# A change to a kernel

A Trainium2 kernel in Tile for eight cores. Each change is traced through the code before it is run; then its result is given, and at the end why.

## The inputs

From the reference program:

~~~python
kernel_name = 'mk_hybrid_d1_jaxref_r4_33d7ad'
~~~

The reference program's inputs, by name, type and shape, before any split over the cores:

~~~text
L0_attn_a_x: bfloat16 [8, 1024, 256]
L0_attn_a_wq: bfloat16 [256, 256]
L0_attn_a_bq: bfloat16 [256]
L0_attn_a_wk: bfloat16 [256, 256]
L0_attn_a_bk: bfloat16 [256]
L0_attn_a_wv: bfloat16 [256, 256]
L0_attn_a_bv: bfloat16 [256]
L0_attn_a_wo: bfloat16 [256, 256]
L0_attn_a_bo: bfloat16 [256]
L0_attn_a_w3d: bfloat16 [3, 256]
L0_attn_a_b3d: bfloat16 [3]
L0_attn_b_Wkqv: bfloat16 [16, 256, 48]
L0_attn_b_bkqv: bfloat16 [16, 48]
L0_ffn_W_r: bfloat16 [256, 256]
L0_ffn_W_k: bfloat16 [256, 256]
L0_ffn_W_v: bfloat16 [256, 256]
L0_ffn_mu_r: bfloat16 [256]
L0_ffn_mu_k: bfloat16 [256]
~~~

## The kernel

This version passes the check below.

~~~python
import concourse.bass as bass
import concourse.tile as tile
from concourse import mybir
F = mybir.ActivationFunctionType
A = mybir.AluOpType
AX = mybir.AxisListType
f32 = mybir.dt.float32
bf = mybir.dt.bfloat16
GROUPS = [list(range(8))]
EPS = 1e-5
def input_shard_spec():
    return {"L0_attn_a_x": (("core_a", "core_b", "hbm"), None, None)}
class K:
    def __init__(self, tc, ins, outs):
        self.tc, self.nc, self.ins, self.outs = tc, tc.nc, ins, outs
    def dep(self, later, earlier, why="order"):
        self.tc.add_manual_dep(
            later.ins, earlier.ins.name,
            mybir.DependencyInfo(mybir.DependencyClass.NoSync, mybir.DependencyReason.DATA),
            reason=why)
    def cp(self, eng, out, in_):
        return self.nc.scalar.copy(out, in_) if eng == "a" else self.nc.vector.tensor_copy(out, in_)
    def load(self):
        nc, c, ins = self.nc, self.c, self.ins
        x = ins["L0_attn_a_x"].rearrange("o (t p) d -> p (o t) d", p=128)
        self.x1 = c.tile([128, 8, 256], bf, name="x1")
        for b in range(4):
            nc.sync.dma_start(out=self.x1[:, 2 * b:2 * b + 2, :], in_=x[:, 2 * b:2 * b + 2, :])
        self.w3 = c.tile([3, 256], bf, name="w3")
        nc.scalar.dma_start(out=self.w3[:], in_=ins["L0_attn_a_w3d"][:, :])
        self.nat, self.cols = {}, {}
        def nat(n, key):
            t = c.tile([128, 2, 256], bf, name="nat_" + n)
            nc.scalar.dma_start(out=t[:], in_=ins[key].rearrange("(c p) d -> p c d", p=128))
            self.nat[n] = t
        def col(n, key):
            t = c.tile([128, 2], bf, name="col_" + n)
            nc.sync.dma_start(out=t[:], in_=ins[key].rearrange("(c p) -> p c", p=128))
            self.cols[n] = t
        nat("wo", "L0_attn_a_wo")
        nat("wv", "L0_attn_a_wv")
        col("bv", "L0_attn_a_bv")
        self.bo = c.tile([1, 256], bf, name="bo")
        nc.sync.dma_start(out=self.bo[:], in_=ins["L0_attn_a_bo"].rearrange("(o d) -> o d", o=1))
        col("muk", "L0_ffn_mu_k")
        col("mur", "L0_ffn_mu_r")
        nat("wk", "L0_ffn_W_k")
        nat("wr", "L0_ffn_W_r")
        nat("wz", "L0_ffn_W_v")
        self.bk = c.tile([1, 16, 48], bf, name="bk")
        nc.sync.dma_start(out=self.bk[:], in_=ins["L0_attn_b_bkqv"].rearrange("(o h) f -> o h f", o=1))
        self.wq_nat = c.tile([128, 2, 16, 48], bf, name="wq_nat")
        wsrc = ins["L0_attn_b_Wkqv"].rearrange("h (c p) f -> p c h f", p=128)
        for cc in range(2):
            nc.sync.dma_start(out=self.wq_nat[:, cc], in_=wsrc[:, cc])
    def consts(self):
        nc, c = self.nc, self.c
        nc.scalar.preload_act_table_set("sqrt_and_others")
        idt = c.tile([128, 128], bf, name="idt")
        nc.vector.memset(idt[:], 1.0)
        nc.gpsimd.affine_select(idt[:], idt[:], pattern=[[1, 128]], compare_op=A.is_equal, fill=0.0,
                                base=0, channel_multiplier=-1)
        self.idt = idt
        self.mhalf = c.tile([128, 8], f32, name="mhalf")
        nc.vector.memset(self.mhalf[:], -0.5)
        self.RQ = c.tile([128, 8, 18], bf, name="RQ")
        self.RK = c.tile([128, 8, 18], bf, name="RK")
        nc.vector.memset(self.RQ[:], 1.0)
        nc.vector.memset(self.RK[:], 1.0)
        self.Vp = c.tile([128, 8, 257], bf, name="Vp")
        nc.vector.memset(self.Vp[:, :, 256:257], 1.0)
    def consts_late(self):
        nc, c = self.nc, self.c
        self.e0 = c.tile([128, 128], bf, name="e0")
        nc.gpsimd.memset(self.e0[:], 0.0)
        nc.gpsimd.memset(self.e0[0:1, :], 1.0)
        self.xnT = []
        for l in range(2):
            t = c.tile([128, 2, 1026], bf, name=f"xnT_f{l}")
            nc.gpsimd.memset(t[:, :, 0:2], 0.0)
            self.xnT.append(t)
        self.V = c.tile([128, 8, 16, 32], bf, name="V")
        nc.gpsimd.memset(self.V[:, :, :, 16:32], 1.0)
    def transposed(self, name):
        nc = self.nc
        src = self.nat[name]
        p = self.pm.tile([128, 2, 256], bf, tag="m", name="wT_ps")
        for dc in range(2):
            for cc in range(2):
                nc.tensor.transpose(p[:, cc, dc * 128:dc * 128 + 128], src[:, dc, cc * 128:cc * 128 + 128], self.idt[:])
        return p
    def weights_a(self):
        nc, c = self.nc, self.c
        p = self.pm.tile([128, 2, 4], bf, tag="m", name="w3_ps")
        for cc in range(2):
            nc.tensor.transpose(p[:, cc, 0:3], self.w3[:, cc * 128:cc * 128 + 128], self.idt[0:3, 0:3])
        self.w3T = c.tile([128, 2, 3], bf, name="w3T")
        nc.vector.tensor_copy(self.w3T[:], p[:, :, 0:3])
    def weights_vo1(self):
        nc, c = self.nc, self.c
        p = self.transposed("wo")
        self.woT = c.tile([128, 2, 256], bf, name="woT")
        nc.scalar.copy(self.woT[:], p[:])
    def weights_vo2(self):
        nc, c = self.nc, self.c
        woT = self.woT
        p = self.pm.tile([128, 2, 256], f32, tag="m", name="wvo_ps")
        for cc in range(2):
            for ec in range(2):
                nc.tensor.matmul(p[:, cc, :], lhsT=self.nat["wv"][:, ec, cc * 128:cc * 128 + 128], rhs=woT[:, ec, :],
                                 start=ec == 0, stop=ec == 1)
        self.wvo = c.tile([128, 2, 256], bf, name="wvo")
        nc.scalar.copy(self.wvo[:], p[:])
        pb = self.pm.tile([1, 256], f32, tag="m", name="ba_ps")
        for ec in range(2):
            nc.tensor.matmul(pb[:], lhsT=self.cols["bv"][:, ec:ec + 1], rhs=woT[:, ec, :], start=ec == 0, stop=False)
        nc.tensor.matmul(pb[:], lhsT=self.idt[0:1, 0:1], rhs=self.bo[:], start=False, stop=True)
        self.ba = c.tile([128, 256], bf, name="ba")
        nc.gpsimd.memset(self.ba[:], 0.0)
        nc.scalar.copy(self.ba[0:1, :], pb[:])
    def weights_ffn1(self, k):
        nc, c = self.nc, self.c
        n, mu = (("wk", "muk"), ("wr", "mur"))[k]
        m32 = c.tile([128, 2, 2], f32, name="mu_" + n)
        nc.gpsimd.tensor_copy(m32[:, 0, :], self.cols[mu][:])
        nc.gpsimd.tensor_scalar(m32[:, 1, :], self.cols[mu][:], -1.0, 1.0, A.mult, A.add)
        p = self.transposed(n)
        w = c.tile([128, 2, 2, 256], bf, name="fw_" + n)
        for s in range(2):
            for cc in range(2):
                nc.scalar.activation(w[:, s, cc, :], p[:, cc, :], F.Copy, scale=m32[:, s, cc:cc + 1])
        self.fw[n] = w
    def weights_ffn2(self):
        nc, c = self.nc, self.c
        p = self.transposed("wz")
        w = c.tile([128, 2, 256], bf, name="fw_wz")
        nc.scalar.activation(w[:], p[:], F.Copy, scale=0.5)
        self.fw["wz"] = w
    def weights_qkv(self):
        nc, c = self.nc, self.c
        self.wv_ = c.tile([128, 3, 2, 256], bf, name="wkqv")
        for f in range(2):
            for g in range(2):
                for cc in range(2):
                    nc.gpsimd.tensor_copy(
                        self.wv_[:, f, cc, 128 * g:128 * g + 128].rearrange("p (r e f) -> p r e f", r=4, e=2),
                        self.wq_nat[:, cc].rearrange("p (r g e) f -> p r g e f", g=2, e=2)[:, :, g, :, 16 * f:16 * f + 16])
        for cc in range(2):
            nc.gpsimd.tensor_copy(self.wv_[:, 2, cc].rearrange("p (h f) -> p h f", f=16), self.wq_nat[:, cc, :, 32:48])
        self.bV = c.tile([128, 256], bf, name="bV")
        nc.gpsimd.memset(self.bV[:], 0.0)
        nc.gpsimd.tensor_copy(self.bV[0:1].rearrange("p (h f) -> p h f", f=16), self.bk[:, :, 32:48])
        bq = c.tile([1, 256], bf, name="bq")
        for g in range(2):
            nc.gpsimd.tensor_copy(bq[:, 128 * g:128 * g + 128].rearrange("p (r e f) -> p r e f", r=4, e=2),
                                  self.bk[:].rearrange("p (r g e) f -> p r g e f", g=2, e=2)[:, :, g, :, 16:32])
        ind = c.tile([128, 8], bf, name="ind")
        nc.gpsimd.memset(ind[:], 0.25)
        nc.gpsimd.affine_select(ind[:], ind[:], pattern=[[-16, 8]], compare_op=A.is_ge, fill=0.0, base=0,
                                channel_multiplier=1)
        nc.gpsimd.affine_select(ind[:], ind[:], pattern=[[16, 8]], compare_op=A.is_ge, fill=0.0, base=15,
                                channel_multiplier=-1)
        self.mq = c.tile([128, 2], f32, name="mq")
        nc.vector.reduce_sum(self.mq[:], ind[:].rearrange("p (r e) -> p e r", e=2), axis=AX.X)
        pb = self.pm.tile([128, 2], f32, tag="m", name="bq_ps")
        for g in range(2):
            nc.tensor.matmul(pb[:, g:g + 1], lhsT=bq[:, 128 * g:128 * g + 128], rhs=self.e0[0:1, 0:1], start=True, stop=True)
        self.bQ = c.tile([128, 2, 2], f32, name="bQ")
        nc.vector.tensor_tensor(self.bQ[:], pb[:, :, None].broadcast_to([128, 2, 2]),
                                self.mq[:, None, :].broadcast_to([128, 2, 2]), A.mult)
    def stats(self, x, nt, tag=""):
        nc, w = self.nc, self.w
        st = w.tile([128, 2, 6], f32, tag="st" + tag, name="st")
        mv = w.tile([128, 2, 2], f32, tag="mv" + tag, name="mv")
        rs = w.tile([128, 2], f32, tag="rs" + tag, name="rs")
        ve = w.tile([128, 2], f32, tag="ve" + tag, name="ve")
        for t in range(nt):
            nc.vector.bn_stats(st[:, t, :], x[t])
        for t in range(nt):
            nc.vector.bn_aggr(mv[:, t, :], st[:, t, :])
        nc.vector.tensor_scalar(ve[:, 0:nt], mv[:, 0:nt, 1], EPS, None, A.add)
        nc.gpsimd.tensor_tensor(rs[:, 0:nt], ve[:, 0:nt], self.mhalf[:, 0:nt], A.pow)
        return mv, rs
    def normT(self, x, nt, dst, ms, evac="d", tag="m"):
        nc, w = self.nc, self.w
        mv, rs = ms
        p = self.pm.tile([128, 2, 256], bf, tag="m", name="lnT_ps")
        for t in range(nt):
            xn = w.tile([128, 256], bf, tag="xn", name="xn")
            nc.vector.tensor_scalar(xn[:], x[t], mv[:, t, 0:1], rs[:, t:t + 1], A.subtract, A.mult)
            for cc in range(2):
                nc.tensor.transpose(p[:, cc, t * 128:t * 128 + 128], xn[:, cc * 128:cc * 128 + 128], self.idt[:])
        self.cp(evac, dst, p[:, :, 0:nt * 128])
    def ln(self, x, nt, dst, evac="d"):
        self.normT(x, nt, dst, self.stats(x, nt), evac)
    def pos(self):
        nc, w = self.nc, self.w
        nt = 8
        p = self.pm.tile([128, nt, 3], f32, tag="m", name="pos_ps")
        for t in range(nt):
            for cc in range(2):
                a = 128 * t
                nc.tensor.matmul(p[:, t, :], lhsT=self.aT[:, cc, a:a + 128], rhs=self.w3T[:, cc], start=cc == 0, stop=cc == 1)
        Q, R = self.RQ, self.RK
        Qv = Q[:, :, 0:12].rearrange("p t (a b j) -> p t a b j", a=2, b=2)
        Rv = R[:, :, 0:12].rearrange("p t (a b j) -> p t b a j", a=2, b=2)
        pb = p[:, :, None, :].broadcast_to([128, nt, 2, 3])
        pt = w.tile([128, nt, 3], f32, tag="ptl", name="ptl")
        pq = w.tile([128, nt, 3], f32, tag="pq", name="pq")
        sv = w.tile([128, nt, 1], f32, tag="sv", name="sv")
        sr = w.tile([128, nt, 1], f32, tag="sr", name="sr")
        nc.vector.tensor_copy(Qv[:, :, 0], pb)
        nc.vector.tensor_tensor(Qv[:, :, 1], pb, Qv[:, :, 0], A.subtract)
        nc.vector.tensor_tensor(pt[:], Qv[:, :, 0, 0], Qv[:, :, 1, 0], A.add)
        nc.vector.tensor_scalar(Rv[:, :, 0], Qv[:, :, 0], -2.0, None, A.mult)
        nc.vector.tensor_tensor(pq[:], pt[:], pt[:], A.mult)
        nc.vector.tensor_scalar(Rv[:, :, 1], Qv[:, :, 1], -2.0, None, A.mult)
        nc.vector.reduce_sum(sv[:], pq[:], axis=AX.X)
        nc.vector.tensor_copy(Q[:, :, 12:13], sv[:])
        nc.vector.tensor_tensor(sr[:], sv[:], Q[:, :, 12:13], A.subtract)
        nc.vector.tensor_copy(Q[:, :, 13:14], sr[:])
        nc.vector.tensor_tensor(Q[:, :, 14:15], sr[:], Q[:, :, 13:14], A.subtract)
        nc.vector.tensor_copy(R[:, :, 15:18], Q[:, :, 12:15])
    def posT(self, b):
        nc = self.nc
        ps = self.pm.tile([18, 2, 256], bf, tag="m", name="posT_ps")
        for t in range(2):
            i = 2 * b + t
            nc.tensor.transpose(ps[:, 0, 128 * t:128 * t + 128], self.RQ[:, i], self.idt[:])
            nc.tensor.transpose(ps[:, 1, 128 * t:128 * t + 128], self.RK[:, i], self.idt[:])
        self.cp("d" if b % 2 == 0 else "a", self.RT[:, :, 256 * b:256 * b + 256], ps[:])
    def g_vproj(self, b, e):
        nc = self.nc
        p = self.pm.tile([128, 2, 256], f32, tag="m", name="vp_ps")
        for t in range(2):
            for cc in range(2):
                nc.tensor.matmul(p[:, t, :], lhsT=self.aT[:, cc, 256 * b + 128 * t:256 * b + 128 * t + 128],
                                 rhs=self.wvo[:, cc, :], start=cc == 0, stop=False)
            nc.tensor.matmul(p[:, t, :], lhsT=self.e0[:], rhs=self.ba[:], start=False, stop=True)
            yield 768, 0
        self.cp(e, self.Vp[:, 2 * b:2 * b + 2, 0:256], p[:])
    def dist(self, b):
        nc, w = self.nc, self.w
        n = 512 * b + 384
        d = self.c.tile([128, n], f32, name=f"dist{b}")
        out = []
        blocks = [(j, 256 * b, 256, 256 * j) for j in range(2 * b + 1)] + [(2 * b + 1, 256 * b + 128, 128, 256 * (2 * b + 1))]
        for lo in range(0, n, 1024):
            hi = min(n, lo + 1024)
            s = self.sq[:, 1024 * (len(self.sqn) % 2):1024 * (len(self.sqn) % 2) + 1024]
            self.sqn.append(0)
            for (j, q0, nq, off) in blocks:
                if lo <= off < hi:
                    nc.tensor.matmul(s[:, off - lo:off - lo + nq], lhsT=self.RT[:, 1, 128 * j:128 * j + 128],
                                     rhs=self.RT[:, 0, q0:q0 + nq], start=True, stop=True)
            nc.vector.tensor_scalar(d[:, lo:hi], s[:, 0:hi - lo], 0.0, None, A.max)
            out.append(nc.scalar.activation(d[:, lo:hi], d[:, lo:hi], F.Sqrt))
        self.d[b] = d
        return out
    def expa(self, b):
        nc = self.nc
        n = 512 * b + 384
        P = self.c.tile([128, n], bf, name=f"Pa{b}")
        out = [nc.scalar.activation(P[:], self.d[b][:], F.Exp, scale=-0.25)]
        for t in range(2):
            off = 256 * (2 * b) if t == 0 else 256 * (2 * b + 1)
            nc.gpsimd.affine_select(P[:, off:off + 128], P[:, off:off + 128], pattern=[[1, 128]], compare_op=A.is_ge,
                                    fill=0.0, base=0, channel_multiplier=-1)
        self.Pa[b] = P
        return out
    def g_ava(self, b):
        nc, w = self.nc, self.w
        P = self.Pa[b]
        mvs = self.lnbufs(2)
        for t in range(2):
            i = 2 * b + t
            o = self.pm.tile([128, 257], f32, tag="m", name="oa_ps")
            for j in range(i + 1):
                off = 256 * j + 128 * t if j <= 2 * b else 256 * j
                nc.tensor.matmul(o[:], lhsT=P[:, off:off + 128], rhs=self.Vp[:, j, :], start=j == 0, stop=j == i)
                if j % 3 == 2 and j < i:
                    yield 768, 0
            yield 257 * (i % 3 + 1), 0
            rd = w.tile([128, 1], f32, tag="rd", name="rd")
            nc.vector.reciprocal(rd[:], o[:, 256:257])
            nc.vector.scalar_tensor_tensor(self.x2[:, i, :], o[:, 0:256], rd[:], self.x1[:, i, :], A.mult, A.add)
    def lnbufs(self, nt):
        return None
    def g_ln(self, x, nt, dst, e):
        ms = self.stats(x, nt)
        yield 0, 2600 if nt == 2 else 1900
        nc, w = self.nc, self.w
        mv, rs = ms
        p = self.pm.tile([128, 2, 256], bf, tag="m", name="lnT_ps")
        xns = []
        for t in range(nt):
            xn = w.tile([128, 256], bf, tag="xn", name="xn")
            nc.vector.tensor_scalar(xn[:], x[t], mv[:, t, 0:1], rs[:, t:t + 1], A.subtract, A.mult)
            xns.append(xn)
        yield 0, 300
        for t in range(nt):
            for cc in range(2):
                nc.tensor.transpose(p[:, cc, t * 128:t * 128 + 128], xns[t][:, cc * 128:cc * 128 + 128], self.idt[:])
        yield 256 * nt, 0
        self.cp(e, dst, p[:, :, 0:nt * 128])
        yield 0, 700
    def g_ffn(self, l, xin, xout, i0, nt, e):
        nc, w = self.nc, self.w
        T = self.xnT[l]
        n = nt * 128
        t0 = 2 + 128 * i0
        yield from self.g_ln([xin[:, i0 + t, :] for t in range(nt)], nt, T[:, :, t0:t0 + n], e)
        pk = self.pm.tile([128, 2, 256], f32, tag="m", name="k_ps")
        q = 0
        for m in range(2):
            for s in range(2):
                for cc in range(2):
                    nc.tensor.matmul(pk[:, m, 0:n], lhsT=self.fw["wk"][:, s, cc, 128 * m:128 * m + 128],
                                     rhs=T[:, cc, t0 - s:t0 - s + n], start=(s == 0 and cc == 0), stop=(s == 1 and cc == 1))
                    q += n
                    if q >= 768:
                        yield q, 0
                        q = 0
        kr = w.tile([128, 2, n], bf, tag="kr", name="kr")
        if e == "a":
            nc.scalar.activation(kr[:], pk[:, :, 0:n], F.Relu)
        else:
            nc.vector.tensor_scalar(kr[:], pk[:, :, 0:n], 0.0, None, A.max)
        k2 = w.tile([128, 2, n], bf, tag="k2", name="k2")
        nc.vector.tensor_tensor(k2[:], kr[:], kr[:], A.mult)
        pr = self.pm.tile([128, 2, 256], f32, tag="m", name="r_ps")
        for t in range(nt):
            for s in range(2):
                for cc in range(2):
                    a = t0 - s + 128 * t
                    nc.tensor.matmul(pr[:, t, :], lhsT=T[:, cc, a:a + 128], rhs=self.fw["wr"][:, s, cc, :],
                                     start=(s == 0 and cc == 0), stop=(s == 1 and cc == 1))
                    q += 256
                    if q >= 768:
                        yield q, 0
                        q = 0
        if q:
            yield q, 0
        th = w.tile([128, nt, 256], bf, tag="th", name="th")
        act = nc.scalar.activation(th[:], pr[:, 0:nt, :], F.Tanh, scale=0.5)
        if l == 0:
            self.later.append(act)
        pv = self.pm.tile([128, 2, 256], f32, tag="m", name="v_ps")
        for t in range(nt):
            for m in range(2):
                nc.tensor.matmul(pv[:, t, :], lhsT=k2[:, m, 128 * t:128 * t + 128], rhs=self.fw["wz"][:, m, :],
                                 start=m == 0, stop=m == 1)
            yield 512, 0
        u = w.tile([128, nt, 256], bf, tag="u", name="u")
        nc.vector.scalar_tensor_tensor(u[:], th[:], 1.0, pv[:, 0:nt, :], A.add, A.mult)
        nc.vector.tensor_tensor(xout, u[:], xin[:, i0:i0 + nt, :], A.add)
    def g_qkv(self, b, e):
        nc = self.nc
        sl = slice(256 * b, 256 * b + 256)
        yield from self.g_ln([self.x3[:, 2 * b + t, :] for t in range(2)], 2, self.bT[:, :, sl], e)
        wk, wq, wv = self.wv_[:, 0], self.wv_[:, 1], self.wv_[:, 2]
        pq = self.pm.tile([128, 2, 256], f32, tag="m", name="qq_ps")
        for g in range(2):
            for cc in range(2):
                nc.tensor.matmul(pq[:, g, :], lhsT=wq[:, cc, 128 * g:128 * g + 128], rhs=self.bT[:, cc, sl],
                                 start=cc == 0, stop=cc == 1)
            yield 512, 0
        for g in range(2):
            for h in range(2):
                if e == "a" and g == 1:
                    nc.scalar.activation(self.QT[:, g, h, sl], pq[:, g, :], F.Identity, bias=self.bQ[:, g, h:h + 1],
                                         scale=self.mq[:, h:h + 1])
                else:
                    nc.vector.tensor_scalar(self.QT[:, g, h, sl], pq[:, g, :], self.mq[:, h:h + 1], self.bQ[:, g, h:h + 1],
                                            A.mult, A.add)
        pk = self.pm.tile([128, 2, 256], f32, tag="m", name="kk_ps")
        for g in range(2):
            for cc in range(2):
                nc.tensor.matmul(pk[:, g, :], lhsT=wk[:, cc, 128 * g:128 * g + 128], rhs=self.bT[:, cc, sl],
                                 start=cc == 0, stop=cc == 1)
            yield 512, 0
        self.cp(e, self.KT[:, :, sl], pk[:])
        p = self.pm.tile([128, 2, 256], f32, tag="m", name="vv_ps")
        for t in range(2):
            for cc in range(2):
                a = 256 * b + 128 * t
                nc.tensor.matmul(p[:, t, :], lhsT=self.bT[:, cc, a:a + 128], rhs=wv[:, cc, :], start=cc == 0, stop=False)
            nc.tensor.matmul(p[:, t, :], lhsT=self.e0[:], rhs=self.bV[:], start=False, stop=True)
            yield 768, 0
        self.cp(e, self.V[:, 2 * b:2 * b + 2, :, 0:16], p[:].rearrange("p t (h f) -> p t h f", f=16))
        yield 0, 600
    def g_layer1(self, b, e):
        yield from self.g_vproj(b, e)
        self.later.extend(self.expa(b))
        yield 0, 1200 + 400 * b
        yield from self.g_ava(b)
        yield from self.g_ffn(0, self.x2, self.x3[:, 2 * b:2 * b + 2, :], 2 * b, 2, e)
        yield from self.g_qkv(b, e)
        self.done.add(b)
    def steps(self):
        out = []
        for i in range(8):
            for g in range(2):
                for jj in range(i + 1):
                    out.append((i, i if jj == 0 else jj - 1, g))
        return out
    def score(self, st, half):
        i, j, g = st
        qs, ks = slice(128 * i, 128 * i + 128), slice(128 * j, 128 * j + 128)
        s = self.sc[:, :, 256 * half:256 * half + 256]
        for r in range(4):
            rows = slice(32 * r, 32 * r + 32)
            self.nc.tensor.matmul(s[:, r, :], lhsT=self.KT[rows, g, ks], rhs=self.QT[rows, g, :, qs],
                                  start=True, stop=True, tile_position=(32 * r, 0))
        return s
    def expb(self, st, s):
        i, j, g = st
        nc = self.nc
        p = self.pp.tile([128, 4, 256], bf, tag="p", name="p")
        nc.scalar.activation(p[:], s, F.Exp)
        if j == i:
            pv = p[:].rearrange("p r (e q) -> p (r e) q", e=2)
            nc.gpsimd.affine_select(pv, pv, pattern=[[0, 8], [1, 128]], compare_op=A.is_ge, fill=0.0, base=0,
                                    channel_multiplier=-1)
        return p
    def avb(self, st, p):
        i, j, g = st
        nc = self.nc
        n = self.avcnt.get(i, 0)
        if n == 0:
            self.av = self.pa.tile([128, 4, 128], f32, tag="av", name="av")
        self.avcnt[i] = n + 1
        av = self.av
        for e in range(2):
            for r in range(4):
                nc.tensor.matmul(av[32 * r:32 * r + 32, 2 * g + e, :], lhsT=self.V[:, j, 4 * r + 2 * g + e, :],
                                 rhs=p[:, r, 128 * e:128 * e + 128], start=n == 0 and e == 0,
                                 stop=n == 2 * i + 1 and e == 1, tile_position=(0, 32 * r), skip_group_check=True)
        if n < 2 * i + 1:
            return False
        self.ot = self.w.tile([128, 4, 128], bf, tag="ot", name="ot")
        nc.vector.tensor_copy(self.ot[:], av[:])
        return True
    def g_norm(self, i):
        nc, w = self.nc, self.w
        ot = self.ot
        yield 0, 900
        p = self.pm.tile([128, 4, 4, 32], bf, tag="m", name="o_ps")
        for hh in range(4):
            nc.tensor.transpose(p[:, hh].rearrange("p r f -> p (r f)"), ot[:, hh, :], self.idt[:])
        yield 512, 0
        rd = w.tile([128, 4, 4], f32, tag="rdb", name="rdb")
        nc.vector.reciprocal(rd[:], p[:, :, :, 16])
        o = w.tile([128, 256], bf, tag="ob", name="ob")
        nc.vector.tensor_tensor(o[:].rearrange("p (r h f) -> p r h f", r=4, h=4), p[:, :, :, 0:16].rearrange("p h r f -> p r h f"),
                                rd[:].rearrange("p h r -> p r h")[:, :, :, None].broadcast_to([128, 4, 4, 16]), A.mult)
        nc.vector.tensor_tensor(self.x4[:, i, :], o[:], self.x3[:, i, :], A.add)
        self.tiles_done.add(i)
    def g_out(self, cc, k, i0, nt):
        yield from self.g_ffn(1, self.x4, self.x5[k][:], i0, nt, "d")
        self.gather(cc, k, i0, nt)
    def dummy(self, n):
        if self.fill is None:
            self.fill = self.pa.tile([128, 512], f32, tag="av", name="fill")
        for _ in range(n):
            self.nc.tensor.matmul(self.fill[:], lhsT=self.idt[:], rhs=self.x1[:, 0:2, :], start=True, stop=True)
    def main(self, cc):
        self.done, self.tiles_done, self.avcnt, self.fill = set(), set(), {}, None
        steps = self.steps()
        RATE = 0.52
        pe = act = 0.0
        work = [[self.g_layer1(b, "a" if b < 2 else "d"), 0.0, b] for b in range(4)]
        outs = list(enumerate(self.chunks))
        pend = []
        free = [0.0, 0.0]
        nexts = 0
        while work or nexts < len(steps) or pend or outs:
            while outs and all(t in self.tiles_done for t in range(outs[0][1][0], sum(outs[0][1]))):
                k, (i0, nt) = outs.pop(0)
                work.append([self.g_out(cc, k, i0, nt), pe + 600, 10 + k])
            cand = []
            if nexts < len(steps) and steps[nexts][0] // 2 in self.done:
                cand.append((free[0], 0, None))
            if pend:
                cand.append((min(x[0] for x in pend), 1, None))
            for it in ([x for x in work if x[2] < 9][:2 if nexts == 0 else 3] + [x for x in work if x[2] >= 9]):
                cand.append((it[1], 2 + it[2], it))
            ready = [x for x in cand if x[0] <= pe]
            if not ready:
                t = min(x[0] for x in cand)
                if nexts == 0 and t - pe > 450:
                    self.dummy(1)
                    pe += 266 if pe > 3400 else 430
                else:
                    pe = t
                continue
            _, kind, it = min(ready, key=lambda x: x[1])
            if kind == 0:
                st = steps[nexts]
                nexts += 1
                sc = self.score(st, nexts % 2)
                pe += 210
                act = max(act, pe + 150) + 904
                free = [free[1], act + 120]
                p = self.expb(st, sc)
                pend.append([act + (1300 if st[0] == st[1] else 120), st, p])
            elif kind == 1:
                x = min(pend, key=lambda x: x[0])
                pend.remove(x)
                if self.avb(x[1], x[2]):
                    gn = self.g_norm(x[1][0])
                    next(gn)
                    work.append([gn, pe + 1100, 9])
                pe += 190
            else:
                try:
                    cols, wait = next(it[0])
                    pe += cols * RATE
                    it[1] = pe + wait
                except StopIteration:
                    work.remove(it)
    def gather(self, cc, idx, i0, nt):
        nc = self.nc
        recv = cc.sems[idx]
        ev = self.every[idx]
        x5 = self.x5[idx]
        inc = cc.remote_dma_broadcast_einops(ev[:], x5[:].rearrange("p t d -> p (t d)"), remote_sem=recv,
                                             repeat="R p f -> S p R f")
        cc.wait_inc(recv, inc, acquire=[ev[:]])
        o = self.outs[0].rearrange("b (t p) d -> p b t d", p=128)
        for t in range(nt):
            nc.sync.dma_start(out=o[:, :, i0 + t, :], in_=ev[:, :, 256 * t:256 * t + 256])
    def run(self):
        tc, nc = self.tc, self.nc
        with tc.tile_pool(name="c", bufs=1) as self.c, tc.tile_pool(name="w", bufs=3) as self.w, \
                tc.tile_pool(name="pp", bufs=4) as self.pp, \
                tc.tile_pool(name="ps", bufs=1, space=bass.MemoryType.PSUM) as self.ps, \
                tc.tile_pool(name="pa", bufs=1, space=bass.MemoryType.PSUM) as self.pa, \
                tc.tile_pool(name="pm", bufs=3, space=bass.MemoryType.PSUM) as self.pm:
            c = self.c
            self.load()
            self.consts()
            self.aT = c.tile([128, 2, 1024], bf, name="aT")
            self.bT = c.tile([128, 2, 1024], bf, name="bT")
            self.RT = c.tile([18, 2, 1024], bf, name="RT")
            self.x2 = c.tile([128, 8, 256], bf, name="x2")
            self.x3 = c.tile([128, 8, 256], bf, name="x3")
            self.x4 = c.tile([128, 8, 256], bf, name="x4")
            self.KT = c.tile([128, 2, 1024], bf, name="KT")
            self.QT = c.tile([128, 2, 2, 1024], bf, name="QT")
            self.d, self.Pa, self.fw = {}, {}, {}
            self.chunks = chunks = [(0, 2), (2, 2), (4, 2), (6, 1), (7, 1)]
            self.x5 = [c.tile([128, nt, 256], bf, name=f"x5_{k}") for k, (_, nt) in enumerate(chunks)]
            self.every = [c.tile([128, 8, nt * 256], bf, name=f"every{k}") for k, (_, nt) in enumerate(chunks)]
            sqs = []
            self.sqn = []
            self.sq = self.ps.tile([128, 2048], f32, tag="sc", name="sq_ps")
            xs = [[self.x1[:, 2 * b + t, :] for t in range(2)] for b in range(4)]
            aTs = [self.aT[:, :, 256 * b:256 * b + 256] for b in range(4)]
            with tc.manual_schedule():
                self.weights_a()
                ms = [self.stats(xs[b], 2, tag="a") for b in range(2)]
                self.weights_vo1()
                self.normT(xs[0], 2, aTs[0], ms[0], "a")
                ms.append(self.stats(xs[2], 2, tag="a"))
                self.weights_vo2()
                self.normT(xs[1], 2, aTs[1], ms[1], "a")
                ms.append(self.stats(xs[3], 2, tag="a"))
                self.consts_late()
                self.normT(xs[2], 2, aTs[2], ms[2], "a")
                self.weights_ffn1(0)
                self.normT(xs[3], 2, aTs[3], ms[3], "d")
                self.pos()
                self.weights_ffn1(1)
                self.weights_ffn2()
                for b in range(4):
                    self.posT(b)
                for b in range(4):
                    sqs += self.dist(b)
                    if b == 1:
                        self.weights_qkv()
            self.later = []
            E = mybir.EngineType
            self.sc = None
            with tc.collective(replica_groups=GROUPS, shared_outs=[e[:] for e in self.every], sems=len(chunks)) as cc:
                with tc.manual_schedule(engines={E.PE, E.Activation}):
                    self.sc = self.ps.tile([128, 4, 512], f32, tag="sc", name="sc")
                    self.main(cc)
                for t in self.later:
                    for q in sqs:
                        self.dep(t, q)
def kernel(tc, ins, outs):
    K(tc, ins, outs).run()
~~~

## The check

Each version is built for the chip and then run in the instruction-level simulator with its race detector on. The run must end, and the outputs must be finite and agree with the reference within bounds. A version can fail by a data race, a semaphore race, a deadlock, NaN or inf, wrong values, a read of memory that it has not written, or a refusal by the build. The simulator fills memory that was never written with NaN and refuses most reads of bytes that still belong to an earlier tile. Tile gives a tile its slot at its first write; tiles of one tag take their slots in the order in which the code first writes them, while other ready work may be reordered; a deadlock over slots is found when the kernel is built.

## Change 1, to the kernel above

~~~diff
--- before.py
+++ after.py
@@ -410,14 +410,16 @@
         s = self.sc[:, :, 256 * half:256 * half + 256]
         for r in range(4):
             rows = slice(32 * r, 32 * r + 32)
-            self.nc.tensor.matmul(s[:, r, :], lhsT=self.KT[rows, g, ks], rhs=self.QT[rows, g, :, qs],
-                                  start=True, stop=True, tile_position=(32 * r, 0))
+            mm = self.nc.tensor.matmul(s[:, r, :], lhsT=self.KT[rows, g, ks], rhs=self.QT[rows, g, :, qs],
+                                       start=True, stop=True, tile_position=(32 * r, 0))
+            if self.lastexp is not None:
+                self.tc.declare_no_dep(mm.ins, self.lastexp.ins, reason="the other half of the score banks")
         return s
     def expb(self, st, s):
         i, j, g = st
         nc = self.nc
         p = self.pp.tile([128, 4, 256], bf, tag="p", name="p")
-        nc.scalar.activation(p[:], s, F.Exp)
+        self.lastexp = nc.scalar.activation(p[:], s, F.Exp)
         if j == i:
             pv = p[:].rearrange("p r (e q) -> p (r e) q", e=2)
             nc.gpsimd.affine_select(pv, pv, pattern=[[0, 8], [1, 128]], compare_op=A.is_ge, fill=0.0, base=0,
@@ -581,7 +583,7 @@
                         self.weights_qkv()
             self.later = []
             E = mybir.EngineType
-            self.sc = None
+            self.sc = self.lastexp = None
             with tc.collective(replica_groups=GROUPS, shared_outs=[e[:] for e in self.every], sems=len(chunks)) as cc:
                 with tc.manual_schedule(engines={E.PE, E.Activation}):
                     self.sc = self.ps.tile([128, 4, 512], f32, tag="sc", name="sc")
~~~

### Trace

1. The hunks, in order.
   - `score`: each of the four matmuls is bound to `mm`; if `self.lastexp` is set, `declare_no_dep(mm.ins, self.lastexp.ins, ...)` is called. It touches the PSUM tile `self.sc`, tag "sc".
   - `expb`: the Exp that reads `s` is kept in `self.lastexp`.
   - `run`: `self.lastexp` starts as None. No shape, tag, semaphore or index changes.

2. Layout of the score tile. `self.sc` is `[128, 4, 512]` f32, so 8 KiB per partition, four banks of 2 KiB. Row r fills bank r exactly. `s = self.sc[:, :, 256 * half:256 * half + 256]` takes columns 0-255 or 256-511 of every bank. The halves therefore split each bank by columns; both halves lie in the same four banks, on all 128 partitions.

3. What the declared pair is. In `main`, `st = steps[nexts]`, `nexts += 1`, then `self.score(st, nexts % 2)`, then `self.expb(st, sc)`.
   - Trip 1: half 1, `lastexp` None, so no declaration; Exp 1 reads columns 256-511.
   - Trip 2: half 0; the four matmuls drop their dependency on Exp 1, which reads half 1.
   - Trip 3: half 1; they drop Exp 2 (half 0). Exp 1, the same-half reader, is not named.
   - Middle trip 40 and last trip 72 (2 × 36 steps) follow the same parity: the dropped Exp is always the one on the other half. Bytes are disjoint.

4. Question: do the bytes being disjoint make the pair safe? Score matmul r of trip 2 writes bank r, columns 0-255, partitions 0-127. Exp 1 reads banks 0-3, columns 256-511, all partitions. These share bank × quadrant. The Trainium skill's PSUM page states that a TensorE write and a ScalarE read in one bank × quadrant collide even at disjoint columns, with the hardware raising `PSUM_COLLISION` rather than stalling. Thus the order the change removes is the order that kept the engines apart.

5. Question: does another line restore that order? Exp 1 waits for score 1 only. Score 2 depends on `KT`, `QT`, and on earlier readers of `sc`: for trip 2 these are the old tile's releases, long past. Between score 1 and score 2 on PE come other ready items in `main`. The AV matmul for step 1 waits on p from Exp 1, and PE is in order, so if `avb` of step 1 precedes score 2, order follows through it. The emission rule decides: `free = [free[1], act + 120]` starts at `[0.0, 0.0]`, so after trip 1 `free[0]` is 0.0 and kind 0 is the smallest kind. Once the block is in `done`, score 2 is ready immediately and is issued directly after score 1, before any `avb`. No AV wait lies between.

6. Timing of that first pair. Steps 1 and 2 are (0,0,0) and (0,0,1), both on block 0. Score 2's four matmuls follow score 1 on PE with nothing to wait for. Exp 1 starts once score 1's matmuls have completed, and takes about 904 ns by the loop's own constant, against 210 ns for a score. Exp 1 and score 2 therefore fall together, or at least nothing orders them.

7. Steady state. At trip 3, `free[0]` is act of trip 1 plus 120, so score 3 is modelled to issue while Exp 2 runs; score 3 needs Exp 1 only. Exp 2 (904 ns) overlaps score 3 on the same four banks. This is the very overlap the change seeks, on nearly every trip. `avb` of step 2 waits for Exp 2 and is normally issued after score 3.

8. Same-half order under the change. Score 3 against Exp 1 is still tracked, since only `lastexp` is dropped. Should the tracker keep only the latest reader, Exp 1 still precedes Exp 2 on ScalarE; the builder's handling is not printed. Exp n against its own score n is untouched: the declaration names the older Exp. RAW holds.

9. Remaining places. `score` of the first step tests `is not None`, and `self.lastexp` is set before `main`. `start=True` of score 2 clears bits across the bank, but the data of the other half stays and is only read, so values are not disturbed by the flag. The argument form of `declare_no_dep` is not printed. No slot or wait cycle is added; removing these edges, with PE and Activation kept in written order, makes no deadlock here.

10. Weighing. The fault is a TensorE write beside a ScalarE read in the same four banks and quadrants, unordered from trip 2 on. Column-disjoint bytes leave finite, right values in a simple byte model, but the check counts bank access without order. The forecast is a race report for a PSUM bank conflict, first between score 2 and Exp 1.

Verdict before the run: it fails with a data race (chance of passing: 10 in 100).

### Result

The version failed with a data race.

~~~text
concourse.bass_interp.WorkerRaceCondition: Worker process crashed during simulation: 1 (exit code 1), 2 (exit code 1), 3 (exit code 1), 4 (exit code 1), 5 (exit code 1), 6 (exit code 1), 7 (exit code 1), 8 (exit code 1)
Worker 1 raised bass_rust.PsumBankConflict: PSUM bank conflict (core 0): Activation READ(sc_450) and the earlier PE WRITE(sc_450) both use PSUM bank 0, partitions 0-31, and nothing orders them: the earlier instruction is PE instruction #388 and engine Activation is only synchronized with PE instructions through #386. Two engines may not access one 2048-byte PSUM bank within the same 32-partition quadrant at the same time, reads included and whether or not their bytes overlap (here partitions 0-127 on PE and 0-127 on Activation): the bank is one single-ported RAM per partition and the hardware  [cut]
Prior Instruction I-672 :  PE Matmult out=[dt.float32@sc_450_set:[[2048, 128], [1, 256]]] in=[dt.bfloat16@QT_161_set+2048:[[4096, 32], [1024, 2], [1, 128]], dt.bfloat16@KT_160_set+1024:[[2048, 32], [1, 128]]] start_tensor_calc=True stop_tensor_calc=True tile_size=(32, 128) tile_position=(0, 0) ldweights=False  layer=timed_kernel
Current Instruction I-670 : ACT Activation wait:S[PE_88]>=193 out=[dt.bfloat16@p_669_set:[[1024, 128], [1, 1024]]] in=[dt.float32@sc_450_set+256:[[2048, 128], [512, 4], [1, 256]], 0, 1, 0] func=ActivationFunctionType.Exp  update:S[Activation_88]++1 layer=timed_kernel
Prior Instruction Traceback:
File "kernel.py", line 595, in kernel
K(tc, ins, outs).run()
File "kernel.py", line 590, in run
self.main(cc)
Fil
~~~

## Trying a fix

Step 4 found it: PE #388, score 2's first matmul (I-672), writes bank 0 beside Exp 1 (I-670), ordered only through #386; `declare_no_dep` dropped that edge. A repair must overlap whole banks: split Exp by banks and declare only rows 0-1 free of its second piece, keeping row tiles apart.

~~~diff
--- before.py
+++ after.py
@@ -413,5 +413,5 @@
             mm = self.nc.tensor.matmul(s[:, r, :], lhsT=self.KT[rows, g, ks], rhs=self.QT[rows, g, :, qs],
                                        start=True, stop=True, tile_position=(32 * r, 0))
-            if self.lastexp is not None:
+            if self.lastexp is not None and r < 2:
                 self.tc.declare_no_dep(mm.ins, self.lastexp.ins, reason="the other half of the score banks")
         return s
@@ -420,5 +420,6 @@
         nc = self.nc
         p = self.pp.tile([128, 4, 256], bf, tag="p", name="p")
-        self.lastexp = nc.scalar.activation(p[:], s, F.Exp)
+        for a in range(2):
+            self.lastexp = nc.scalar.activation(p[:, 2 * a:2 * a + 2, :], s[:, 2 * a:2 * a + 2, :], F.Exp)
         if j == i:
             pv = p[:].rearrange("p r (e q) -> p (r e) q", e=2)
~~~

Rows 0-1 write banks 0-1, while the piece named by `lastexp` reads banks 2-3. Their edge to the first piece stays, and rows 2-3 keep their edge to the second, so no bank is shared without order. No PSUM is added and both pieces fill `p`. The risk is that the declaration hides an edge to the first piece as well, or that the split exposes another race; both seem unlikely. Chance of passing: 88 in 100.

The patched version passed the check.

The pass confirms the bank-wise split, though the patched version was not run on a chip. The patch cures the fault: rows 0-1 may overlap the second Exp piece, in banks 2-3. It gives up the overlap of a whole score with the previous Exp, since rows 2-3 wait for that piece. The sentence that a repair must overlap whole banks holds only for a repair that keeps some of the overlap: taking the declaration out would restore the order too. The declaration now names a pair in separate banks, and no run shows that it still removes an edge.

## Why change 1 failed

The deciding rule stands in the message and on the PSUM page of the Trainium skill: two engines may not access one bank × quadrant at the same time, even in disjoint columns. Before the change the tracked dependency on the previous Exp protected these lines. A chip would be harmed too: the page reports `PSUM_COLLISION` and mostly wrong data for colliding reads.

The trace in hindsight. Steps 4 and 5 decided it, the first with the rule and the second with the pair. One sentence of step 5 is false: "Between score 1 and score 2 on PE come other ready items". Kind 0 is the smallest and is ready at once, so score 2 is taken next, as the same step then says. The result settles the doubt of step 6, whether anything orders the two. Step 8 leaves the tracker's treatment of older readers open, and step 9 the argument form of `declare_no_dep`; the build took the call. The comfort that step 8 offers for a tracker with only the latest reader is false: with the edge from score 3 to Exp 2 dropped, the fact that Exp 1 precedes Exp 2 on ScalarE does not put score 3 after Exp 1. In the patched version the edge from rows 0-1 to the first piece of the previous Exp is not declared away, and that piece follows the older Exps on ScalarE.

To carry over. When a change removes a dependency between two engines because their PSUM bytes are disjoint, check whether the accesses share a 2 KiB bank and a 32-partition quadrant, and whether any other wait still orders them.
